# A change to a kernel

A Trainium2 kernel in Tile. Each change is traced through the code before it is run; then its result is given, and at the end why.

## The reference

~~~python
import numpy as np
import jax
import jax.numpy as jnp
def _softmax(x, axis=-1):
    return jax.nn.softmax(x, axis=axis)
def _gelu(x):
    return jax.nn.gelu(x, approximate=True)
def _silu(x):
    return jax.nn.silu(x)
def _sigmoid(x):
    return jax.nn.sigmoid(x)
def _layernorm(x, axis=-1, eps=1e-05):
    m = jnp.mean(x, axis=axis, keepdims=True)
    v = jnp.var(x, axis=axis, keepdims=True)
    return (x - m) / jnp.sqrt(v + eps)
def _scatter_add(tgt, idx, src, axis=0):
    return tgt.at[idx].add(src)
def _segment_sum(src, seg, n):
    return jax.ops.segment_sum(src, seg, n)
kernel_name = 'mk_gnn_resnorm_d1_gnn_r8_3df9fb'
def setup_inputs(seed: int=0):
    np.random.seed(seed)
    _w = jnp.asarray
    def _rec_inputs():
        import jax
        import jax.numpy as jnp
        _gk = jax.random.key(seed)
        x = -0.0006008 + 1.001 * jax.random.normal(jax.random.fold_in(_gk, 1), (6250, 128), jnp.float32)
        src = jax.random.randint(jax.random.fold_in(_gk, 2), (100000,), 0, 6250, jnp.int32)
        dst = jax.random.randint(jax.random.fold_in(_gk, 3), (100000,), 0, 6250, jnp.int32)
        _o = jnp.argsort(dst, stable=True)
        src = src[_o]
        dst = dst[_o]
        edge_attr_128 = 0.000167468 + 1.0002 * jax.random.normal(jax.random.fold_in(_gk, 11), (100000, 128), jnp.float32)
        return (x, src, dst, edge_attr_128)
    x, src, dst, edge_attr_128 = _rec_inputs()
    def _L0_gnn_setup():
        import jax, jax.numpy as jnp
        import numpy as np
        N_NODES = 2500
        N_EDGES = 40000
        D = 128
        LN_EPS = 1e-05
        key = jax.random.key(seed)
        k1, k2, k3, k4 = jax.random.split(key, 4)
        x = jax.random.normal(k1, (N_NODES, D), dtype=jnp.float32)
        edge_index = jax.random.randint(k2, (2, N_EDGES), 0, N_NODES, dtype=jnp.int64)
        edge_attr = jax.random.normal(k3, (N_EDGES, D), dtype=jnp.float32)
        W = jax.random.normal(k4, (3 * D, D), dtype=jnp.float32) / np.sqrt(3 * D)
        b = jnp.zeros((D,), dtype=jnp.float32)
        gamma = jnp.ones((D,), dtype=jnp.float32)
        beta = jnp.zeros((D,), dtype=jnp.float32)
        return {'x': x, 'edge_index': edge_index, 'edge_attr': edge_attr, 'W': W, 'b': b, 'gamma': gamma, 'beta': beta}
    _L0_gnn_all = _L0_gnn_setup()
    _L0_gnn_in = {k: v for k, v in _L0_gnn_all.items() if k in ('W', 'b', 'gamma', 'beta')}
    del _L0_gnn_all
    return {'x': x, 'src': src, 'dst': dst, 'edge_attr_128': edge_attr_128, 'L0_gnn_W': _L0_gnn_in['W'], 'L0_gnn_b': _L0_gnn_in['b'], 'L0_gnn_gamma': _L0_gnn_in['gamma'], 'L0_gnn_beta': _L0_gnn_in['beta']}
def reference(x, src, dst, edge_attr_128, L0_gnn_W, L0_gnn_b, L0_gnn_gamma, L0_gnn_beta):
    import jax
    import jax.numpy as jnp
    def _L0_gnn_ref(x, edge_index, edge_attr, W, b, gamma, beta):
        import jax, jax.numpy as jnp
        import numpy as np
        N_NODES = 2500
        N_EDGES = 40000
        D = 128
        LN_EPS = 1e-05
        row, col = (edge_index[0], edge_index[1])
        msg_in = jnp.concatenate([x[row], x[col], edge_attr], axis=-1)
        h = msg_in @ W + b
        mu = jnp.mean(h, axis=-1, keepdims=True)
        var = jnp.mean(jnp.square(h - mu), axis=-1, keepdims=True)
        h = (h - mu) * jax.lax.rsqrt(var + LN_EPS) * gamma + beta
        msg = jax.nn.relu(h)
        out = jax.ops.segment_sum(msg, row, num_segments=x.shape[0])
        return out
    edge_index = jnp.stack([src, dst])
    x = _layernorm(x + _L0_gnn_ref(x, edge_index, edge_attr_128, L0_gnn_W, L0_gnn_b, L0_gnn_gamma, L0_gnn_beta), axis=-1)
    return x
_drawn_inputs = setup_inputs
def setup_inputs(seed=0):
    import zlib
    import numpy as np
    out = dict(_drawn_inputs(seed))
    spreads = {'L0_gnn_b': (0.0, 0.1), 'L0_gnn_gamma': (1.0, 0.2), 'L0_gnn_beta': (0.0, 0.1)}
    factors = {}
    for name, (base, spread) in spreads.items():
        noise = np.random.default_rng([zlib.crc32(name.encode()), seed]).standard_normal(out[name].shape)
        drawn = base * np.exp(spread * noise) if base else spread * noise
        out[name] = jnp.asarray(drawn.astype(out[name].dtype))
    for name, factor in factors.items():
        out[name] = (out[name] * factor).astype(out[name].dtype)
    return out
~~~

## The kernel

This version passes the check below. Parts that the changes do not touch are left out, as marked.

~~~python
from contextlib import ExitStack
import concourse.bass as bass
import concourse.tile as tile
from concourse import mybir
from concourse._compat import with_exitstack
from concourse.masks import make_identity
F32 = mybir.dt.float32
BF16 = mybir.dt.bfloat16
I32 = mybir.dt.int32
AF = mybir.ActivationFunctionType
ALU = mybir.AluOpType
AX = mybir.AxisListType
P = 128
D = 128
LN_EPS = 1e-5
N = 6250
E = 100000
TILES = 782
LAST = E - (TILES - 1) * P
NB, BN = 50, 125
RUN = 8
# ... lines 22 to 37 stand in the diff
BIG = 1.0e4
def first_tiles():
    out = [0]
    for n, _, _, _ in SPLITS:
        out.append(out[-1] + n)
    assert out[-1] == TILES
    return out
def dram_ap(t, offset, ap):
    return bass.AP(tensor=t.tensor, offset=t.offset + offset, ap=ap)
def col_bc(t, n):
    return t.unsqueeze(2).to_broadcast([t.shape[0], t.shape[1], n])
def row_bc(t, n):
    return t.unsqueeze(1).to_broadcast([t.shape[0], n, t.shape[1]])
def flat(t):
    return t.rearrange("p t d -> p (t d)")
def fast_path(ctx, tc, io, bad_d):
    nc = tc.nc
    first_tile = first_tiles()
    const = ctx.enter_context(tc.tile_pool(name="const", bufs=1))
    dram = ctx.enter_context(tc.tile_pool(name="dram", bufs=1, space=bass.MemoryType.DRAM))
    psum = ctx.enter_context(tc.tile_pool(name="psum", bufs=1, space=bass.MemoryType.PSUM))
    xb_d = [dram.tile([3, hi - lo, D], BF16, name=f"xb_d{k}") for k, (lo, hi) in enumerate(TABLES)]
    drel_d = dram.tile([PIECES, PT * P], BF16, name="drel_d")
    sorted_d = [dram.tile([NB * k * P + n * P, ROW], F32, name=f"sorted{s}")
                for s, (n, k, _, _) in enumerate(SPLITS)]
    tabs = ctx.enter_context(tc.tile_pool(name="tabs", bufs=1))
    place_pool = ctx.enter_context(tc.tile_pool(name="place", bufs=1))
    edge = ctx.enter_context(tc.tile_pool(name="edge", bufs=2))
    early = ExitStack()
    setup = early.enter_context(tc.tile_pool(name="setup", bufs=1))
# ... lines 68 to 93 stand in the diff
    nc.gpsimd.iota(iota_i, pattern=[[1, P]], base=0, channel_multiplier=0)
    part_i = const.tile([P, 1], I32, name="part_i")
    nc.gpsimd.iota(part_i, pattern=[[1, 1]], base=0, channel_multiplier=1)
    ident = const.tile([P, P], F32, name="ident")
    make_identity(nc, ident)
    spare_i = setup.tile([P, TMAX], I32, name="spare_i")
    nc.gpsimd.iota(spare_i, pattern=[[P, TMAX]], base=0, channel_multiplier=1)
    eps = const.tile([P, 1], F32, name="eps")
    nc.vector.memset(eps, LN_EPS)
# ... lines 103 to 128 stand in the diff
    def clear(s, p0, n, queue):
        _, k, f, _ = SPLITS[s]
        parts = 2 * (k * P - f) // RUN
        return queue.dma_start(
            dram_ap(sorted_d[s], 2 * (p0 * k * P + f) * ROW,
                    [[RUN * ROW, parts], [2 * k * P * ROW, n], [1, RUN * ROW]]),
            row_bc(flat(empty[:parts, :, :]), n))
    sgn = const.tile([P, D], F32, name="sgn")
# ... lines 137 to 140 left out
    def signs():
        nc.vector.tensor_scalar(sgn, gamma_bc, 0.0, 2.0, op0=ALU.is_ge, op1=ALU.mult)
        nc.vector.tensor_scalar(sgn, sgn, -1.0, None, op0=ALU.add)
    def weights(j0, j1):
        nc.vector.tensor_reduce(wsum[:, j0:j1], w3[:, j0:j1, :], axis=AX.X, op=ALU.add)
        nc.vector.tensor_scalar(wmean[:, j0:j1], wsum[:, j0:j1], 1.0 / D, None, op0=ALU.mult)
        for j in range(j0, j1):
            nc.vector.scalar_tensor_tensor(w[:, j, :], w3[:, j, :], wmean[:, j:j + 1], sgn,
                                           op0=ALU.subtract, op1=ALU.mult)
    def biases():
        nc.vector.tensor_reduce(wsum[:, 3:4], b_bc.unsqueeze(1), axis=AX.X, op=ALU.add)
        nc.vector.tensor_scalar(wmean[:, 3:4], wsum[:, 3:4], 1.0 / D, None, op0=ALU.mult)
        nc.vector.scalar_tensor_tensor(bias, b_bc, wmean[:, 3:4], sgn, op0=ALU.subtract,
                                       op1=ALU.mult)
    bkt = const.tile([P, TILES], F32, name="bkt")
    bkt_h = const.tile([P, TILES], BF16, name="bkt_h")
    sloc = const.tile([P, TILES], F32, name="sloc")
    src_f = setup.tile([P, TILES], F32, name="src_f")
    def source_blocks(t0, t1):
        c = slice(t0, t1)
        nc.vector.tensor_copy(src_f[:, c], src_i[:, c])
        nc.vector.tensor_scalar(sloc[:, c], src_f[:, c], 0.5, 1.0 / NB, op0=ALU.add, op1=ALU.mult)
        nc.vector.tensor_scalar(sloc[:, c], sloc[:, c], -0.5, MAGIC, op0=ALU.add, op1=ALU.add)
        nc.vector.tensor_scalar(sloc[:, c], sloc[:, c], -MAGIC, None, op0=ALU.add)
        nc.vector.scalar_tensor_tensor(bkt[:, c], sloc[:, c], -float(NB), src_f[:, c],
                                       op0=ALU.mult, op1=ALU.add)
        nc.vector.tensor_copy(bkt_h[:, c], bkt[:, c])
        nc.vector.tensor_scalar(src_f[:, c], bkt[:, c], 0.5, -0.25, op0=ALU.mult, op1=ALU.add)
        nc.vector.tensor_scalar(src_f[:, c], src_f[:, c], MAGIC, None, op0=ALU.add)
        nc.vector.tensor_scalar(src_f[:, c], src_f[:, c], -MAGIC, None, op0=ALU.add)
        for s, (_, k, _, _) in enumerate(SPLITS):
            u0, u1 = max(t0, first_tile[s]), min(t1, first_tile[s + 1])
            if u0 < u1:
                nc.vector.scalar_tensor_tensor(bkt[:, u0:u1], src_f[:, u0:u1],
                                               2.0 * k * P - 2.0, bkt[:, u0:u1],
                                               op0=ALU.mult, op1=ALU.add)
# ... lines 177 to 192 stand in the diff
        nc.vector.tensor_reduce(ends[:, :, 1], dst_f, axis=AX.X, op=ALU.max)
        for h in range(2):
            nc.vector.tensor_scalar(ends[:, h, :], ends[:, h, :], dst_f[:, h, 0:1], None,
                                    op0=ALU.subtract)
        nc.vector.tensor_scalar(ends[:, :, 0], ends[:, :, 0], 0.0, None, op0=ALU.is_lt)
        nc.vector.tensor_scalar(ends[:, :, 1], ends[:, :, 1], WN - 0.5, None, op0=ALU.is_gt)
        for h in range(2):
            nc.vector.tensor_tensor(bad[:HALF, h:h + 1], ends[:, h, 0:1], ends[:, h, 1:2],
                                    op=ALU.add)
# ... lines 202 to 208 stand in the diff
            nc.vector.tensor_scalar(base_t[:, q0:q1], base_f[:, q0:q1], float(lo), float(hi - WN),
                                    op0=ALU.max, op1=ALU.min)
            nc.vector.tensor_scalar(base_c[:, q0:q1], base_t[:, q0:q1], -float(lo), None,
                                    op0=ALU.add)
    def check_bases():
        nc.vector.tensor_tensor(base_t, base_t, base_f, op=ALU.not_equal)
        nc.vector.tensor_reduce(bad[0:1, 3:4], base_t.unsqueeze(1), axis=AX.X, op=ALU.add)
# ... lines 216 to 248 stand in the diff
                if lo <= n0 < hi:
# ... lines 250 to 255 stand in the diff
        nc.vector.memset(r, -1.0)
    def places(s, t0, T):
        cap = SPLITS[s][1] * P
        oh = place_pool.tile([P, NB, TMAX], BF16, name="oh")
        sc = place_pool.tile([P, NB, TMAX], BF16, name="sc")
        far = place_pool.tile([P, NB, TMAX], F32, name="far")
        oh_v, sc_v, far_v = [
# ... lines 263 to 278 stand in the diff
        yield
        nc.vector.tensor_tensor(at, room[s], ps[:, 0:NB], op=ALU.add)
# ... lines 281 to 286 stand in the diff
        for k, (wt, v) in enumerate(((ident_h, sc_v), (ident, far_v))):
            for b in range(0, NB, PG):
                g = min(PG, NB - b)
                nc.tensor.matmul(sums[:, :g * T], wt, flat(v[:, b:b + g, :]),
                                 start=(k == 0 and b == 0), stop=(k == 1 and b + PG >= NB),
                                 skip_group_check=True)
        yield
        pos_t = place_pool.tile([P, TMAX], F32, name="pos")
        pos = pos_t[:, :T]
        nc.vector.tensor_reduce(pos, sums[:, :PG * T].rearrange("p (g t) -> p t g", g=PG),
                                axis=AX.X, op=ALU.add)
        place = place_pool.tile([P, TMAX], F32, name="place")
        nc.vector.scalar_tensor_tensor(place[:, :T], pos, 2.0, bkt[:, t0:t0 + T],
                                       op0=ALU.mult, op1=ALU.add)
        over = place_pool.tile([P, TMAX], F32, name="over")
        nc.vector.tensor_scalar(over[:, :T], pos, cap - 0.5, None, op0=ALU.is_gt)
        other = place_pool.tile([P, TMAX], F32, name="other")
        nc.vector.scalar_tensor_tensor(other[:, :T], spare[:, :T],
                                       float(NB * cap + (t0 - first_tile[s]) * P),
                                       place[:, :T], op0=ALU.add, op1=ALU.subtract)
# ... lines 307 to 312 stand in the diff
            n = place_pool.tile([P, NB], F32, name="n_edges")
            nc.vector.tensor_scalar(n, r, 1.0, None, op0=ALU.add)
            lo = place_pool.tile([P, NB], F32, name="lo")
            nc.vector.tensor_scalar(lo, n, float(f), None, op0=ALU.is_lt)
            nc.vector.scalar_tensor_tensor(lo, n, float(k * P), lo, op0=ALU.is_gt, op1=ALU.add)
            red = place_pool.tile([P, 1], F32, name="red")
            nc.vector.tensor_reduce(red, lo.unsqueeze(1), axis=AX.X, op=ALU.max)
            nc.vector.tensor_tensor(bad[:, 2:3], bad[:, 2:3], red, op=ALU.add)
    HS, DG = 8, 3
    hs_all = [const.tile([P, PT, ROW], F32, name=f"hs{i}") for i in range(HS)]
# ... lines 323 to 344 stand in the diff
        win = edge.tile([P, D], BF16, name="win", bufs=6)
        i = nc.sync.dma_start(win[:3 * WN, :], xb_d[k][:, bass.ds(base, WN), :])
        held["win", q] = win
        return i
    def edge_hot(q):
        if q >= PIECES:
            return
        m = min(PT, TILES - q * PT)
        c0 = q % DG * PT * P
        oh = edge.tile([P, PT * P], BF16, name="ohd", bufs=3)
        nc.vector.tensor_scalar(oh[:, :m * P], held[q // DG][1][:, c0:c0 + m * P], part_w, None,
                                op0=ALU.is_equal)
        held["oh", q] = oh
    def edges(s, q):
        t0 = q * PT
        m = min(PT, TILES - t0)
        c0 = q % DG * PT * P
        eT = held[q // DG][0][:, c0:c0 + m * P]
        oh, win = held.pop(("oh", q)), held.pop(("win", q))
        hs = hs_all[q % HS]
        hp = psum.tile([P, PT, P], F32, name="hp", bufs=2)
        for j in range(m):
            at = slice(j * P, (j + 1) * P)
            nc.tensor.matmul(hp[:, j, :], eT[:, at], w[:, 2, :], start=True, stop=False)
            nc.tensor.matmul(hp[:, j, :], oh[:3 * WN, at], win[:3 * WN, :],
                             start=False, stop=True)
        evict = nc.scalar.copy(hs[:, :m, 0:D], hp[:, :m, :])
        evicts[q] = evict
        with tc.issue_after(evict.ins):
            nc.scalar.copy(hs[:, :m, D], sloc[:, t0:t0 + m])
        for j in range(m):
            t = t0 + j
            parts = P if t < TILES - 1 else LAST
            i = nc.gpsimd.indirect_dma_start(
                out=sorted_d[s][:, :],
                out_offset=bass.IndirectOffsetOnAxis(ap=place_i[:parts, t:t + 1], axis=0),
                in_=hs[:parts, j, :], in_offset=None,
# ... lines 382 to 387 stand in the diff
        late["blk"] = ctx.enter_context(tc.tile_pool(name="blk", bufs=2))
        late["fin"] = ctx.enter_context(tc.tile_pool(name="fin", bufs=2))
    KMAX = max(k for _, k, _, _ in SPLITS)
    MS = 3
    msg_all = [const.tile([P, KMAX, ACW], F32, name=f"msg{i}") for i in range(MS)]
    for m_ in msg_all:
        nc.gpsimd.memset(m_[:, :, D:ACW], 1.0)
    cut = const.tile([P, D], F32, name="cut")
    g2 = const.tile([P, D], F32, name="g2")
    beta2 = const.tile([P, D], F32, name="beta2")
    def cuts():
        t = const.tile([P, D], F32, name="tmp_g")
        nc.vector.tensor_tensor(g2, gamma_bc, sgn, op=ALU.mult)
        nc.vector.tensor_scalar(t, g2, 1.0e-30, None, op0=ALU.max)
        nc.vector.reciprocal(t, t)
        nc.vector.tensor_tensor(t, t, beta_bc, op=ALU.mult)
        nc.vector.tensor_scalar(t, t, -1.0, BIG, op0=ALU.mult, op1=ALU.min)
        nc.vector.tensor_scalar(cut, t, -BIG, None, op0=ALU.max)
        nc.vector.tensor_scalar(t, t, BIG, None, op0=ALU.is_lt)
        nc.vector.tensor_tensor(g2, g2, t, op=ALU.mult)
        nc.vector.tensor_tensor(beta2, beta_bc, t, op=ALU.mult)
    class Block:
        made = 0
        def __init__(self, s, b):
            self.s, self.b, self.k = s, b, SPLITS[s][1]
# ... lines 413 to 423 stand in the diff
                            [[2 * k * ROW, P], [1, 2 * k * ROW]]))
                late["pair"] = pair
            pair = late["pair"]
            self.hl = bass.AP(tensor=pair.tensor, offset=pair.offset + self.b % 2 * ROW,
                              ap=[list(pair.ap[0]), [2 * ROW, k], [1, ROW]])
            self.ohe = blk.tile([P, KMAX, P], F32, name="ohe", bufs=3)
            nc.vector.tensor_tensor(self.ohe[:, :k, :],
                                    self.hl[:, :, D:D + 1].to_broadcast([P, k, P]),
# ... lines 432 to 438 stand in the diff
        def middle(self):
# ... lines 440 to 456 stand in the diff
            std = blk.tile([P, KMAX], F32, name="std")
            nc.scalar.activation(std[:, :k], ss[:, :k], AF.Sqrt, bias=eps, scale=1.0 / D)
            rstd = blk.tile([P, KMAX], F32, name="rstd")
            nc.vector.reciprocal(rstd[:, :k], std[:, :k])
            for (j0, m), sel in zip(self.groups(), sels):
                for j in range(m):
                    nc.vector.scalar_tensor_tensor(self.msg[:, j0 + j, 0:D], sel[:, j, :],
                                                   rstd[:, j0 + j:j0 + j + 1], cut,
                                                   op0=ALU.mult, op1=ALU.max)
        def end(self):
            k, b = self.k, self.b
            pa = psum.tile([P, 512], F32, name="pa")
# ... lines 469 to 473 left out
            else:
                nc.vector.tensor_tensor(acc[:, b, :], acc[:, b, :], pa[:, :ACW], op=ALU.add)
    FG = 5
    def finish(b0):
        fin = late["fin"]
        xs = fin.tile([P, FG, D], F32, name="xs")
        nc.sync.dma_start(flat(xs), io["xblk"][:, b0 * D:(b0 + FG) * D])
        y = fin.tile([P, FG, D], F32, name="y")
        nc.vector.tensor_tensor(y, acc[:, b0:b0 + FG, 0:D], row_bc(g2, FG), op=ALU.mult)
        nc.vector.tensor_tensor(y, y, xs, op=ALU.add)
        st = fin.tile([P, FG, 6], F32, name="fst")
        mv = fin.tile([P, FG, 2], F32, name="fmv")
        for j in range(FG):
            nc.vector.scalar_tensor_tensor(y[:, j, :], beta2, acc[:, b0 + j, D:D + 1], y[:, j, :],
                                           op0=ALU.mult, op1=ALU.add)
            nc.vector.bn_stats(st[:, j, :], y[:, j, :])
            nc.vector.bn_aggr(mv[:, j, :], st[:, j, :])
        std = fin.tile([P, FG], F32, name="fstd")
        nc.scalar.activation(std, mv[:, :, 1], AF.Sqrt, bias=eps)
        rstd = fin.tile([P, FG], F32, name="frstd")
        nc.vector.reciprocal(rstd, std)
        for j in range(FG):
            nc.vector.tensor_scalar(y[:, j, :], y[:, j, :], mv[:, j, 0:1], rstd[:, j:j + 1],
# ... lines 497 to 565 stand in the diff
            return
        if queue:
            x = Block(*queue.pop(0))
            x.begin()
            stage.append(x)
        if len(stage) > 1 or not queue:
            n_mid = [x for x in stage if not hasattr(x, "mid")]
            if n_mid and (len(n_mid) > 1 or not queue):
                n_mid[0].middle()
                n_mid[0].mid = True
        done = [x for x in stage if hasattr(x, "mid")]
        if len(done) > 1 or (done and not queue and len(stage) == len(done)):
            done[0].end()
            stage.remove(done[0])
# ... lines 580 to 608 stand in the diff
                q0 = (i - LAG) * NB // (slots - LAG)
                q1 = (i - LAG + 1) * NB // (slots - LAG)
# ... lines 611 to 624 stand in the diff
    n_done = 0
    while queue or stage:
        step()
        last = [x for x in ended if x.s == n_split - 1]
        while len(last) >= (n_done + 1) * FG:
            finish(n_done * FG)
            n_done += 1
    assert n_done * FG == NB
@with_exitstack
def gnn_resnorm_kernel(ctx, tc, io):
    nc = tc.nc
    keep = ctx.enter_context(tc.tile_pool(name="keep", bufs=1))
    bad_t = keep.tile([1, 1], I32, name="bad_t")
    with ExitStack() as inner:
        fast_path(inner, tc, io, bad_t)
    flag = nc.values_load(bad_t[0:1, 0:1], min_val=0, max_val=1 << 20,
                          skip_runtime_bounds_check_because="a sum of small counts")
    with tc.If(flag > 0):
        with ExitStack() as inner:
            general_path(inner, tc, io)
G_CHUNK = 16
G_GROUP = 4
G_NODES = 8
def general_path(ctx, tc, io):
    nc = tc.nc
    src, dst, ea = io["src"], io["dst"], io["ea"]
    n_rows = -(-(N + P) // P) * P
    zrows = n_rows // P
    const = ctx.enter_context(tc.tile_pool(name="g_const", bufs=1))
    dram = ctx.enter_context(tc.tile_pool(name="g_dram", bufs=1, space=bass.MemoryType.DRAM))
    psum = ctx.enter_context(tc.tile_pool(name="g_psum", bufs=2, space=bass.MemoryType.PSUM))
# ... lines 656 to 658 left out
    groups = [(b0, min(G_NODES, NB - b0)) for b0 in range(0, NB, G_NODES)]
    def by_block(t, b0, n):
        return dram_ap(t, b0 * D, [[NB * D, BN], [D, n], [1, D]])
    x_sb = const.tile([P, NB, D], F32, name="g_x_sb")
    nc.sync.dma_start(flat(x_sb), io["xblk"])
    ident = const.tile([P, P], F32, name="g_ident")
    make_identity(nc, ident)
    wn = const.tile([P, 2, D], F32, name="g_wn")
    nc.scalar.dma_start(wn, io["W"][0:2 * D, :].rearrange("(k p) d -> p k d", p=P))
# ... lines 668 to 678 left out
    before = const.tile([P, P], F32, name="g_before")
    nc.vector.tensor_scalar(before, kmm, 0.0, None, op0=ALU.is_ge)
    spare_i = const.tile([P, 1], I32, name="g_spare_i")
    nc.gpsimd.iota(spare_i, pattern=[[1, 1]], base=N, channel_multiplier=1)
    spare = const.tile([P, 1], F32, name="g_spare")
    nc.vector.tensor_copy(spare, spare_i)
    with tc.tile_pool(name="g_node", bufs=2) as node:
# ... lines 686 to 689 left out
        for b0, n in groups:
            xa = node.tile([P, G_NODES, D], F32, name="g_xa")
            xb = node.tile([P, G_NODES, D], F32, name="g_xb")
            for j in range(n):
                pt = psum.tile([P, G_GROUP, D], F32, name="g_pt")
                nc.tensor.transpose(pt[:, 0, :BN], x_sb[:BN, b0 + j, :], ident[:BN, :BN])
                xT = node.tile([P, D], F32, name="g_xT")
# ... lines 697 to 712 left out
    with tc.tile_pool(name="g_load", bufs=2) as load, tc.tile_pool(name="g_work", bufs=2) as work:
        for e0, parts, n in chunks:
# ... lines 715 to 729 left out
            for j0 in range(0, n, G_GROUP):
# ... lines 731 to 748 left out
                first = work.tile([P, G_GROUP], F32, name="g_first")
# ... lines 750 to 760 left out
                eT = work.tile([P, G_GROUP, P], F32, name="g_eT")
# ... lines 762 to 803 left out
    with tc.tile_pool(name="g_fin", bufs=2) as fin:
# ... lines 805 to 827 left out
def kernel(**inputs):
# ... lines 829 to 838 left out
    xT = xp.reshape(P, NB, D).transpose(2, 1, 0).reshape(D, NB * P)
# ... lines 840 to 843 left out
    srcT = np.pad(src, (0, pad)).reshape(TILES, P).T
    eT = np.pad(ea, ((0, pad), (0, 0))).T
    dstC = np.pad(dst, (0, PIECES * PT * P - E), mode="edge").reshape(PIECES, PT * P)
# ... lines 847 to 854 left out
    io = {k[3:]: nc.dram_tensor(k, v.shape, mybir.dt.from_np(v.dtype), kind="ExternalInput").ap()
          for k, v in arrays.items()}
    io["out"] = nc.dram_tensor("out", (P, NB * D), F32, kind="ExternalOutput").ap()
# ... lines 858 to 861 left out
~~~

## The check

Each version is built for the chip and then run in the instruction-level simulator with its race detector on. The run must end, and the outputs must be finite and agree with the reference within bounds. A version can fail by a data race, a semaphore race, a deadlock, NaN or inf, wrong values, a read of memory that it has not written, or a refusal by the build. The simulator fills memory that was never written with NaN and refuses most reads of bytes that still belong to an earlier tile. Tile gives a tile its slot at its first write; tiles of one tag take their slots in the order in which the code first writes them, while other ready work may be reordered; a deadlock over slots is found when the kernel is built.

## Change 1, to the kernel above

~~~diff
--- before.py
+++ after.py
@@ -22,16 +22,16 @@
 NPAD = 6400
 PT = 4
 WN = 42
-TABLES = [(0, 1024), (512, 6656)]
-FIRST_TABLE = 28
+TABLES = [(0, 512), (0, 1536), (1024, 6656)]
 PIECES = 196
+TABLE_FROM = [0, 13, 40, PIECES]
 HALF = PIECES // 2
-SPLITS = [(160, 4, 312, [16, 48, 48, 48]), (160, 4, 312, [54, 54, 52]), (160, 4, 312, [54, 54, 52]),
-          (160, 4, 312, [54, 54, 52]), (142, 4, 272, [48, 48, 46])]
-TMAX = 54
-PG = 9
+SPLITS = [(208, 5, 424, [8, 24, 56, 60, 60]), (208, 5, 424, [52] * 4), (204, 5, 416, [51] * 4),
+          (162, 4, 316, [54] * 3)]
+EARLY = 22
+TMAX = 60
+PG = 8
 XG = 4
-G = 4
 ROW = 132
 ACW = 130
 MAGIC = 12582912.0
@@ -68,26 +68,28 @@
     proj_pool = early.enter_context(tc.tile_pool(name="proj", bufs=2))
     xT_of = {}
     def load_x(g, k):
-        xT = proj_pool.tile([P, XG * P], F32, name="xT", bufs=4)
+        xT = proj_pool.tile([P, XG * P], F32, name="xT", bufs=3)
         n = min(XG * P, (NPAD if k == 0 else TABLES[-1][1]) - g * XG * P)
         nc.sync.dma_start(xT[:, :n], io[("xT", "xN")[k]][:, g * XG * P:g * XG * P + n])
         xT_of[g, k] = xT
     n0 = SPLITS[0][3][0]
-    src_i = setup.tile([P, TILES], I32, name="src_i")
-    nc.sync.dma_start(src_i[:, :n0], io["srcT"][:, :n0])
-    load_x(0, 1)
-    dst_i = setup.tile([HALF, 2, PT * P], I32, name="dst_i")
-    nc.sync.dma_start(dst_i, io["dstC"])
-    load_x(1, 1)
-    nc.sync.dma_start(src_i[:, n0:], io["srcT"][:, n0:])
     b_bc = const.tile([P, D], F32, name="b_bc")
     gamma_bc = const.tile([P, D], F32, name="gamma_bc")
     beta_bc = const.tile([P, D], F32, name="beta_bc")
     w3 = const.tile([P, 3, D], F32, name="w3")
+    w_in = io["W"].rearrange("(k p) d -> p k d", p=P)
+    src_i = setup.tile([P, TILES], I32, name="src_i")
+    dst_i = setup.tile([HALF, 2, PT * P], I32, name="dst_i")
+    base_i = setup.tile([1, PIECES], I32, name="base_i")
+    nc.scalar.dma_start(w3[:, 1, :], w_in[:, 1, :])
+    nc.sync.dma_start(src_i[:, :n0], io["srcT"][:, :n0])
     nc.scalar.dma_start(gamma_bc, dram_ap(io["gamma"], 0, [[0, P], [1, D]]))
-    nc.scalar.dma_start(w3, io["W"].rearrange("(k p) d -> p k d", p=P))
-    base_i = setup.tile([1, PIECES], I32, name="base_i")
+    load_x(0, 1)
+    nc.scalar.dma_start(dst_i, io["dstC"])
+    nc.sync.dma_start(src_i[:, n0:], io["srcT"][:, n0:])
     nc.scalar.dma_start(base_i, io["base"])
+    nc.scalar.dma_start(w3[:, 2, :], w_in[:, 2, :])
+    nc.scalar.dma_start(w3[:, 0, :], w_in[:, 0, :])
     for t, v in ((b_bc, io["b"]), (beta_bc, io["beta"])):
         nc.scalar.dma_start(t, dram_ap(v, 0, [[0, P], [1, D]]))
     iota_i = const.tile([P, P], I32, name="iota_i")
@@ -103,26 +105,28 @@
     ones_h = const.tile([P, P], BF16, name="ones_h")
     nc.vector.memset(ones_h, 1.0)
     iota_row = const.tile([P, P], F32, name="iota_row")
-    nc.vector.tensor_copy(iota_row, iota_i)
     beside = psum.tile([P, 512], F32, name="beside")
     iota_p, zero_p, at = beside[:, 0:P], beside[:, P:P + 1], beside[:, 2 * P:2 * P + NB]
-    nc.vector.tensor_copy(iota_p, iota_i)
-    nc.vector.memset(zero_p, 0.0)
     part = const.tile([P, 1], F32, name="part")
-    nc.vector.tensor_copy(part, part_i)
     before = const.tile([P, P], BF16, name="before")
-    nc.vector.tensor_scalar(before, iota_row, part, None, op0=ALU.is_gt)
     ident_h = const.tile([P, P], BF16, name="ident_h")
-    nc.vector.tensor_copy(ident_h, ident)
     spare = const.tile([P, TMAX], F32, name="spare")
-    nc.vector.tensor_copy(spare, spare_i)
     part_w = const.tile([P, 1], F32, name="part_w")
     over_w = const.tile([P, 2], F32, name="over_w")
-    nc.vector.tensor_scalar(over_w[:, 0:1], part, WN - 0.5, float(WN), op0=ALU.is_gt, op1=ALU.mult)
-    nc.vector.tensor_scalar(over_w[:, 1:2], part, 2 * WN - 0.5, float(WN), op0=ALU.is_gt,
-                            op1=ALU.mult)
-    nc.vector.tensor_tensor(part_w, part, over_w[:, 0:1], op=ALU.subtract)
-    nc.vector.tensor_tensor(part_w, part_w, over_w[:, 1:2], op=ALU.subtract)
+    def constants():
+        nc.vector.tensor_copy(iota_p, iota_i)
+        nc.vector.tensor_copy(iota_row, iota_i)
+        nc.vector.tensor_copy(part, part_i)
+        nc.vector.memset(zero_p, 0.0)
+        nc.vector.tensor_scalar(before, iota_row, part, None, op0=ALU.is_gt)
+        nc.vector.tensor_copy(spare, spare_i)
+        nc.vector.tensor_scalar(over_w[:, 0:1], part, WN - 0.5, float(WN), op0=ALU.is_gt,
+                                op1=ALU.mult)
+        nc.vector.tensor_scalar(over_w[:, 1:2], part, 2 * WN - 0.5, float(WN), op0=ALU.is_gt,
+                                op1=ALU.mult)
+        nc.vector.tensor_tensor(part_w, part, over_w[:, 0:1], op=ALU.subtract)
+        nc.vector.tensor_tensor(part_w, part_w, over_w[:, 1:2], op=ALU.subtract)
+        nc.vector.tensor_copy(ident_h, ident)
     empty = const.tile([P, RUN, ROW], F32, name="empty")
     nc.gpsimd.memset(empty, 0.0)
     nc.gpsimd.memset(empty[:, :, D:D + 1], 200.0)
@@ -177,16 +181,18 @@
         if t1 == TILES:
             for p0 in range(LAST, P, 32):
                 nc.vector.memset(bkt_h[p0:p0 + 32, TILES - 1:TILES], 99.0)
-    bad = const.tile([P, 4], F32, name="bad")
+    bad = const.tile([P, 5], F32, name="bad")
     nc.vector.memset(bad, 0.0)
     dst_f = setup.tile([HALF, 2, PT * P], F32, name="dst_f")
-    def windows():
-        nc.vector.tensor_copy(flat(dst_f), flat(dst_i))
-        drel = setup.tile([HALF, 2, PT * P], BF16, name="drel")
-        for h in range(2):
-            nc.vector.tensor_scalar(drel[:, h, :], dst_f[:, h, :], dst_f[:, h, 0:1], None,
-                                    op0=ALU.subtract)
-        nc.sync.dma_start(drel_d.rearrange("(p h) e -> p (h e)", h=2), flat(drel))
+    drel = setup.tile([HALF, 2, PT * P], BF16, name="drel")
+    def windows(k):
+        if k == 0:
+            nc.vector.tensor_copy(flat(dst_f), flat(dst_i))
+        else:
+            nc.vector.tensor_scalar(drel[:, k - 1, :], dst_f[:, k - 1, :], dst_f[:, k - 1, 0:1],
+                                    None, op0=ALU.subtract)
+        if k == 2:
+            nc.gpsimd.dma_start(drel_d.rearrange("(p h) e -> p (h e)", h=2), flat(drel))
     def check_windows():
         ends = setup.tile([HALF, 2, 2], F32, name="ends")
         nc.vector.tensor_reduce(ends[:, :, 0], dst_f, axis=AX.X, op=ALU.min)
@@ -202,7 +208,7 @@
     base_f = setup.tile([1, PIECES], F32, name="base_f")
     base_t = setup.tile([1, PIECES], F32, name="base_t")
     base_c = const.tile([1, PIECES], I32, name="base_c")
-    pieces_of = [(0, FIRST_TABLE), (FIRST_TABLE, PIECES)]
+    pieces_of = list(zip(TABLE_FROM, TABLE_FROM[1:]))
     def bases():
         nc.vector.tensor_copy(base_f, base_i)
         for (q0, q1), (lo, hi) in zip(pieces_of, TABLES):
@@ -216,33 +222,35 @@
     xa = tabs.tile([P, NB, 3 * D], BF16, name="xa")
     acc = tabs.tile([P, NB, ACW], F32, name="acc")
     n_proj = [-(-NB // XG), TABLES[-1][1] // (XG * P)]
-    def project_a(g, k):
-        m = min(XG, NB - g * XG) if k == 0 else XG
+    def project(g, k):
+        t0 = g * XG
+        m = min(XG, NB - t0) if k == 0 else XG
         xT = xT_of.pop((g, k))
-        ps = psum.tile([P, 4, P], F32, name="hp", bufs=2)
+        ps = psum.tile([P, XG, P], F32, name=("sel", "tr")[g % 2], bufs=2)
         for j in range(m):
             nc.tensor.matmul(ps[:, j, :], xT[:, j * P:(j + 1) * P], w[:, k, :],
                              start=True, stop=True)
-        xT_of["ps", g, k] = ps
-    def project_b(g, k):
-        t0 = g * XG
-        m = min(XG, NB - t0) if k == 0 else XG
-        ps = xT_of.pop(("ps", g, k))
+        yield
         full = ps[:, :m, :]
         if k == 0:
             o = [xa[:, t0:t0 + m, i * D:(i + 1) * D] for i in range(3)]
-            full_t = proj_pool.tile([P, XG, D], F32, name="full")
+            full_t = proj_pool.tile([P, XG, D], F32, name="full", bufs=2)
             full = full_t[:, :m, :]
             nc.vector.tensor_tensor(full, ps[:, :m, :], row_bc(bias, m), op=ALU.add)
+            yield
         else:
-            xb_t = proj_pool.tile([P, 3, XG, D], BF16, name="xb")
+            xb_t = proj_pool.tile([P, 3, XG, D], BF16, name="xb", bufs=4)
             o = [xb_t[:, i, :, :] for i in range(3)]
         nc.scalar.copy(o[0], full)
-        rest_t = proj_pool.tile([P, XG, D], F32, name="rest")
+        yield
+        rest_t = proj_pool.tile([P, XG, D], F32, name="rest", bufs=2)
         rest = rest_t[:, :m, :]
         nc.vector.tensor_tensor(rest, full, o[0], op=ALU.subtract)
+        yield
         nc.scalar.copy(o[1], rest)
+        yield
         nc.vector.tensor_tensor(o[2], rest, o[1], op=ALU.subtract)
+        yield
         if k == 1:
             n0 = g * XG * P
             for (lo, hi), t in zip(TABLES, xb_d):
@@ -250,6 +258,7 @@
                     nc.sync.dma_start(
                         dram_ap(t, (n0 - lo) * D, [[XG * D, P], [(hi - lo) * D, 3], [1, XG * D]]),
                         xb_t.rearrange("p i t d -> p i (t d)"))
+        yield
     room = [const.tile([P, NB], F32, name=f"room{s}") for s in range(len(SPLITS))]
     place_i = const.tile([P, TILES], I32, name="place_i")
     for r in room:
@@ -263,16 +272,18 @@
             bass.AP(tensor=t.tensor, offset=t.offset, ap=[list(t.ap[0]), [T, NB], [1, T]])
             for t in (oh, sc, far)]
         nc.vector.tensor_tensor(oh_v, row_bc(bkt_h[:, t0:t0 + T], NB),
-                                col_bc(iota_p[:, :NB], T),
-                                op=ALU.is_equal)
+                                col_bc(iota_p[:, :NB], T), op=ALU.is_equal)
+        yield
         nc.vector.tensor_tensor_scan(flat(sc_v), flat(oh_v),
                                      zero_p.to_broadcast([P, NB * T]), 0.0,
                                      op0=ALU.add, op1=ALU.max)
+        yield
         end = place_pool.tile([P, NB + 1], F32, name="end")
         nc.vector.memset(end[:, 0:1], 0.0)
         nc.vector.tensor_copy(end[:, 1:], sc_v[:, :, T - 1])
         cnt = place_pool.tile([P, NB], BF16, name="cnt")
         nc.vector.tensor_tensor(cnt, end[:, 1:], end[:, :NB], op=ALU.subtract)
+        yield
         ps = psum.tile([P, 512], F32, name="pa")
         nc.tensor.matmul(ps[:, 0:NB], before, cnt, start=True, stop=True)
         nc.tensor.matmul(ps[:, NB:2 * NB], ones_h, cnt, start=True, stop=True)
@@ -281,6 +292,7 @@
         nc.vector.tensor_tensor(room[s], room[s], ps[:, NB:2 * NB], op=ALU.add)
         nc.vector.tensor_tensor(at, at, end[:, :NB], op=ALU.subtract)
         nc.vector.tensor_tensor(far_v, oh_v, col_bc(at, T), op=ALU.mult)
+        yield
         nc.vector.tensor_tensor(sc_v, sc_v, oh_v, op=ALU.mult)
         yield
         sums = psum.tile([P, 512], F32, name="pa")
@@ -307,6 +319,10 @@
         nc.vector.tensor_tensor(other[:, :T], other[:, :T], over[:, :T], op=ALU.mult)
         nc.vector.tensor_tensor(place_i[:, t0:t0 + T], place[:, :T], other[:, :T], op=ALU.add)
         yield
+    def check_early():
+        n = place_pool.tile([P, NB], F32, name="n_edges")
+        nc.vector.tensor_scalar(n, room[0], SPLITS[0][2] - 0.5, None, op0=ALU.is_gt)
+        nc.vector.tensor_reduce(bad[:, 4:5], n.unsqueeze(1), axis=AX.X, op=ALU.max)
     def check_rooms():
         for s, r in enumerate(room):
             _, k, f, _ = SPLITS[s]
@@ -323,22 +339,24 @@
     for h in hs_all:
         nc.gpsimd.memset(h[:, :, D:ROW], 0.0)
     held, evicts = {}, {}
-    def edge_loads(q):
+    def edge_loads(q, queue=None):
         if q % DG or q >= PIECES:
             return
         t0 = q * PT
         g = min(DG, PIECES - q)
         eT = edge.tile([P, DG * PT * P], F32, name="eT", bufs=2)
-        cols = min(g * PT * P, (TILES - t0) * P)
-        nc.sync.dma_start(eT[:, :cols], io["eT"][:, t0 * P:t0 * P + cols])
         db = edge.tile([P, DG * PT * P], BF16, name="db", bufs=2)
-        nc.sync.dma_start(db[:, :g * PT * P],
-                          dram_ap(drel_d, q * PT * P, [[0, P], [1, g * PT * P]]))
+        for n in ([(0, g)] if q else [(i, 1) for i in range(g)]):
+            c0, c1 = n[0] * PT * P, min((n[0] + n[1]) * PT * P, (TILES - t0) * P)
+            nc.sync.dma_start(eT[:, c0:c1], io["eT"][:, t0 * P + c0:t0 * P + c1])
+            c1 = (n[0] + n[1]) * PT * P
+            (nc.sync if q else nc.gpsimd).dma_start(
+                db[:, c0:c1], dram_ap(drel_d, t0 * P + c0, [[0, P], [1, c1 - c0]]))
         held[q // DG] = (eT, db)
     def edge_window(q):
         if q >= PIECES:
             return
-        k = int(q >= FIRST_TABLE)
+        k = sum(q >= x for x in TABLE_FROM[1:])
         base = nc.values_load(base_c[0:1, q:q + 1], engines=[mybir.EngineType.SP],
                               min_val=0, max_val=TABLES[k][1] - TABLES[k][0] - WN,
                               skip_runtime_bounds_check_because="kept inside the table")
@@ -382,6 +400,9 @@
             )
             tc.declare_no_dep(i.ins, group=f"scatter{s}", reason="rows of different edges")
             tc.add_to_no_dep_group(f"scatter{s}", i.ins)
+            if q < EARLY:
+                tc.declare_no_dep(i.ins, group="clear", reason="see check_early")
+                tc.add_to_no_dep_group("early", i.ins)
     late = {}
     def open_late():
         early.close()
@@ -413,11 +434,11 @@
             self.msg = msg_all[Block.made % MS]
             Block.made += 1
         def groups(self):
-            return [(j0, min(G, self.k - j0)) for j0 in range(0, self.k, G)]
+            return [(0, self.k)] if self.k <= PT else [(0, 3), (3, self.k - 3)]
         def begin(self):
             blk, k = late["blk"], self.k
             if self.b % 2 == 0:
-                pair = blk.tile([P, 2 * KMAX, ROW], F32, name="hl", bufs=3)
+                pair = blk.tile([P, 2 * KMAX, ROW], F32, name="hl", bufs=2)
                 nc.sync.dma_start(
                     flat(pair[:, :2 * k, :]),
                     dram_ap(sorted_d[self.s], self.b * k * P * ROW,
@@ -432,7 +453,7 @@
                                     row_bc(iota_p, k), op=ALU.is_equal)
             self.ohn = blk.tile([P, KMAX, P], BF16, name="ohn", bufs=3)
             for j0, m in self.groups():
-                tr = psum.tile([P, G, P], F32, name="tr", bufs=2)
+                tr = psum.tile([P, PT, P], F32, name="tr", bufs=2)
                 for j in range(m):
                     nc.tensor.transpose(tr[:, j, :], self.ohe[:, j0 + j, :], ident)
                 nc.scalar.copy(self.ohn[:, j0:j0 + m, :], tr[:, :m, :])
@@ -440,17 +461,23 @@
             blk, k = late["blk"], self.k
             ss = blk.tile([P, KMAX], F32, name="ss")
             sq = blk.tile([P, P], F32, name="sq")
-            sels = []
+            sels, at_end = [], self.s == n_split - 1
             for j0, m in self.groups():
-                sel = psum.tile([P, G, P], F32, name="sel", bufs=2)
+                sel = psum.tile([P, PT, P], F32, bufs=2,
+                                name="hp" if at_end and (self.b + j0) % 2 else "sel")
                 sels.append(sel)
-                nc.tensor.matmul(sel[:, :m, :], ident, self.hl[:, j0:j0 + m, 0:D],
-                                 start=True, stop=False)
+                rows = self.hl[:, j0:j0 + m, 0:D]
+                on_pe = j0 == 0
+                if on_pe:
+                    nc.tensor.matmul(sel[:, :m, :], ident, rows, start=True, stop=False)
                 for j in range(m):
                     for i in range(3):
                         nc.tensor.matmul(sel[:, j, :], self.ohn[:, j0 + j, :],
                                          xa[:, self.b, i * D:(i + 1) * D],
-                                         start=False, stop=(j == m - 1 and i == 2))
+                                         start=not on_pe and i == 0,
+                                         stop=(j == m - 1 and i == 2) if on_pe else i == 2)
+                if not on_pe:
+                    nc.vector.tensor_tensor(sel[:, :m, :], sel[:, :m, :], rows, op=ALU.add)
                 for j in range(m):
                     nc.scalar.activation(sq, sel[:, j, :], AF.Square,
                                          accum_out=ss[:, j0 + j:j0 + j + 1])
@@ -497,69 +524,76 @@
                                     op0=ALU.subtract, op1=ALU.mult)
         nc.sync.dma_start(io["out"][:, b0 * D:(b0 + FG) * D], flat(y))
     n_split = len(SPLITS)
-    def place_parts(s):
-        out, t = [], first_tile[s]
-        for T in SPLITS[s][3]:
-            out.append(lambda t=t, T=T: places(s, t, T))
-            t += T
-        assert t == first_tile[s + 1]
-        return out
     def run(g, n=1):
         for _ in range(n):
             next(g, None)
-    first = places(0, 0, n0)
+    n_step = 8
+    pieces = []
+    for s in range(n_split):
+        t = first_tile[s]
+        for T in SPLITS[s][3]:
+            pieces.append((t / PT, places(s, t, T)))
+            t += T
+        assert t == first_tile[s + 1]
     order = ExitStack()
     order.enter_context(tc.manual_schedule(engines={
         mybir.EngineType.PE, mybir.EngineType.DVE, mybir.EngineType.Activation,
         mybir.EngineType.SP}))
-    for p0 in range(0, NB // 2, 5):
-        clear(0, p0, 5, nc.gpsimd)
-    source_blocks(0, n0)
+    constants()
     signs()
     weights(1, 2)
-    project_a(0, 1)
-    run(first)
+    groups = [project(0, 1)]
+    run(groups[0])
+    first, second = pieces[0][1], pieces[1][1]
+    source_blocks(0, n0)
+    load_x(1, 1)
+    windows(0)
+    run(groups[0], 2)
+    windows(1)
     load_x(2, 1)
-    load_x(3, 1)
-    windows()
+    run(groups[0], 1)
+    windows(2)
     edge_loads(0)
-    project_b(0, 1)
-    project_a(1, 1)
-    run(first, 2)
+    run(groups[0], 2)
     bases()
-    project_b(1, 1)
-    weights(2, 3)
-    run(first, 2)
     for q in range(3):
         edge_window(q)
-    edge_loads(3)
+    load_x(3, 1)
+    run(first, 4)
+    weights(2, 3)
+    groups.append(project(1, 1))
+    run(groups[1], 2)
+    run(first, 2)
     edge_hot(0)
+    run(first)
+    run(groups[1])
+    groups.append(project(2, 1))
+    run(groups[2], 2)
+    source_blocks(n0, 8 * n0)
+    run(first)
     edge_hot(1)
-    source_blocks(n0, TILES)
-    weights(0, 1)
-    biases()
-    place_steps = []
-    for s in range(n_split):
-        t = first_tile[s]
-        for T in SPLITS[s][3]:
-            if t:
-                g = places(s, t, T)
-                if s == 0:
-                    place_steps += [(t + T * k / 4, g, 1) for k in range(4)]
-                else:
-                    place_steps += [(t, g, 2), (t + T / 2, g, 2)]
-            t += T
-        assert t == first_tile[s + 1]
-    side_x = []
-    todo = [(g, 1) for g in range(2, n_proj[1])] + [(g, 0) for g in range(n_proj[0])]
-    for i, x in enumerate(todo):
-        side_x.append(lambda x=x: project_a(*x))
-        def rest(x=x, ahead=todo[i + 2:i + 3]):
-            project_b(*x)
-            for y in ahead:
-                load_x(*y)
-        side_x.append(rest)
-    side_x += [check_windows, check_bases, cuts]
+    run(second, 3)
+    run(groups[1])
+    run(groups[2])
+    todo = [(g, 1) for g in range(3, n_proj[1])] + [(g, 0) for g in range(n_proj[0])]
+    loads = todo[1:]
+    others = {1: lambda: source_blocks(8 * n0, TILES // 2),
+              3: lambda: source_blocks(TILES // 2, TILES),
+              4: lambda: weights(0, 1), 5: biases, 10: check_early, 44: check_windows,
+              45: check_bases, 46: cuts, 48: lambda: open_late()}
+    steps_at = {}
+    for n, (want, g) in enumerate(pieces):
+        if n == 0:
+            continue
+        if n == 1:
+            at_slots = [0, 0, 0, 1, 1]
+        elif want <= first_tile[1] / PT + 1:
+            at_slots = [int(want) - n_step - (2 if n == 2 else 4) + i for i in range(n_step)]
+            at_slots = [max(1, x) for x in at_slots]
+        else:
+            at_slots = [int(want) - 12] * 5 + [int(want) - 7] * 3
+        for x in at_slots:
+            steps_at.setdefault(x, []).append(g)
     queue = []
     def step():
         if not queue and not stage:
@@ -580,29 +614,40 @@
             ended.append(done[0])
     stage, ended = [], []
     LAG = 5
-    n_x, done_x = len(side_x), 0
+    cleared = {s: 0 for s in range(n_split)}
+    def clear_pairs(s, n):
+        for p0 in range(cleared[s], min(cleared[s] + n, NB // 2)):
+            i = clear(s, p0, 1, nc.sync)
+            if s == 0:
+                tc.declare_no_dep(i.ins, group="early", reason="see check_early")
+                tc.add_to_no_dep_group("clear", i.ins)
+            cleared[s] = p0 + 1
     for s, (n_tiles, _, _, _) in enumerate(SPLITS):
         p0, p1 = first_tile[s] // PT, -(-first_tile[s + 1] // PT)
         slots = p1 - p0
         for i in range(slots):
             q = p0 + i
-            edge_loads(q + 4)
+            for g in groups:
+                run(g)
+            edge_loads(q + 3)
             w_in = edge_window(q + 3)
             edge_hot(q + 2)
             edges(s, q)
-            if s + 1 < n_split and 5 <= i < 5 + NB // 2:
+            if s == 0:
+                if todo and (q % 3 if todo[0][1] else q % 2 == 0):
+                    groups = groups[-5:] + [project(*todo.pop(0))]
+                    run(groups[-1])
+                    if loads:
+                        load_x(*loads.pop(0))
+                if q in others:
+                    others[q]()
+                if 2 <= i:
+                    clear_pairs(0, 2)
+            if s + 1 < n_split and i >= slots - 30:
                 with tc.issue_after(w_in.ins):
-                    clear(s + 1, i - 5, 1, nc.sync)
-            ahead = min(16 + 12 * (q + 1), 64 + 5.2 * (q - 3)) if q > 3 else 16 + 12 * (q + 1)
-            while place_steps and place_steps[0][0] <= ahead:
-                run(*place_steps.pop(0)[1:])
-            if s == 0:
-                want = min(n_x, int(1.4 * (i + 1)))
-                for _ in range(want - done_x):
-                    side_x.pop(0)()
-                done_x = want
-            if s == 0 and not side_x and not late:
-                open_late()
+                    clear_pairs(s + 1, 1)
+            for g in steps_at.pop(q, []):
+                run(g)
             if s > 0 and i == LAG:
                 queue += [(s - 1, b) for b in range(NB)]
             if s > 0 and i >= LAG:
@@ -611,14 +656,16 @@
                 for _ in range(q1 - q0):
                     step()
         if s == 0:
+            assert not todo and late
             order.close()
+    assert not steps_at and all(cleared[s] == NB // 2 for s in cleared)
     check_rooms()
     total = psum.tile([P, 512], F32, name="pa")
     ones_f = const.tile([P, 1], F32, name="ones_f")
     nc.vector.memset(ones_f, 1.0)
-    nc.tensor.matmul(total[0:1, 0:4], ones_f, bad, start=True, stop=True)
+    nc.tensor.matmul(total[0:1, 0:5], ones_f, bad, start=True, stop=True)
     bad_n = const.tile([1, 1], F32, name="bad_n")
-    nc.vector.tensor_reduce(bad_n, total[0:1, 0:4].unsqueeze(1), axis=AX.X, op=ALU.add)
+    nc.vector.tensor_reduce(bad_n, total[0:1, 0:5].unsqueeze(1), axis=AX.X, op=ALU.add)
     nc.vector.tensor_copy(bad_d, bad_n)
     ended.clear()
     queue += [(n_split - 1, b) for b in range(NB)]
~~~

### Trace

1. Hunks in order.
 - Constants: `TABLES` has three entries, `TABLE_FROM`, four `SPLITS` (k=5,5,5,4), `EARLY`, TMAX 60, PG 8.
 - Loads: `xT` bufs 3, `w3` in thirds, `dst_i` on the Activation queue.
 - `constants()` is deferred.
 - `bad` has 5 columns; `windows(k)` is split and its DMA moves to gpsimd.
 - `project` is a generator using PSUM tags `sel`/`tr`.
 - `places` has 8 segments; `check_early` is new.
 - `edge_loads` loads piece by piece at q=0; scatters with q<22 skip the order against clears.
 - Block: groups (0,3),(3,2), `hl` bufs 2, a DVE add into `sel`, tag `hp` at the end.
 - Driver: new slot tables, clears for split 0 inside the loop.

2. Counts. 208+208+204+162 = 782. Parts: 8+24+56+60+60 = 208, 4·52 = 208, 4·51 = 204, 3·54 = 162. `first_tile` = 0, 208, 416, 620, 782; /4 gives 0, 52, 104, 155, 196 rounded up, so no piece straddles splits. In `places`, PG·T = 480 ≤ 512 columns, one bank. Scan totals reach 60, exact in BF16. Clear parts: 2·216/8 = 54, 54, 2·224/8 = 56, 2·196/8 = 49, all exact.

3. Capacities. A bucket expects 532 edges in splits 0 and 1, 522 in split 2, 413 in split 3; the bounds 424..640, 416..640 and 316..512 lie more than four deviations away. Spare rows start at NB·cap and `sorted_d` has n·P of them.

4. Are the windows inside their tables? The base grows about 32 nodes a piece. q=12: about 384, limit 512−42 = 470. q=39: about 1248, limit 1494. q=40: about 1280, above 1024. q=195: about 6240, limit 6614. `k = sum(q >= x ...)` gives 0, 1, 2 and matches `pieces_of`.

5. Are tables written before the first read traced? `project(0,1)` runs 1+2+1+2 = 6 segments; the sixth holds the DMA, before `edge_window(0)`. Table 1 needs groups 0..2: group 1 has had 4 segments before the loop, group 2 three, so their DMAs come at q=1 and q=2; the first read is `edge_window(13)` at q=10. Table 2 needs groups 2..12: groups 3..12 start at q=1,2,4,5,7,8,10,11,13,14, group 12's DMA at q=19, and `edge_window(40)` comes at q=37.

6. Could rotating setup tiles deadlock under the fixed order?
 - `xT`, 3 slots: `load_x(3,1)` takes group 0's slot, whose matmuls were issued earlier; later loads follow one group start each.
 - `xb`, 4 slots: group g writes at q_g+1; group g−4's DMA is at q_(g−4)+5 = q_g−1.
 - `rest`, 2 slots: write at q_g+2 for k=1 and at q_g+3 for k=0, group g−2's last read at q_g+1 at the latest.
 - `full`: k=0 groups start at 16,18,...,40; write at q_g+1, earlier last read at q_g−1.
 - `sel`/`tr`: each is read by segment 3 and rotates over about four groups.
 Every slot wait points backwards in the code.

7. `groups[-5:] + [...]` drops a generator only after six newer ones, at least 9 slots for the k=1 groups started in the loop. Six or seven segments are done by then.

8. Do two `places` generators overlap on `oh` or `pa` (one slot each)? First: 4+2+1+1 = 8. Second: 3, then `[0,0,0,1,1]`. Third: want 8 gives `[1,1,1,1,2,3,4,5]`, appended after the second's entries of slot 1. Then 10..17, 25..32, 40..47. Later ones: 53×5 and 58×3, through 170×5 and 175×3. No overlap. `pa` is written in segment 4 and read in 5, written in 7 and read in 8; the 5/3 split leaves no `pa` tile open across a Block's `end`. Each part finishes before its edges: 47 < 52, 58 < 65, 175 < 182.

9. Source blocks: (0,8), (8,64) before `run(second,3)` on tiles 8..31. The third part reads 32..87 at slot 1, after `others[1]` wrote 64..390. Tiles 391.. come at q=3. `weights(0,1)` at q=4 and `biases` at 5 precede k=0 projections at q=16. `constants()` precedes the uses of `iota_p`, `part_w`, `before`, `spare` and `ident_h`.

10. Edge loads. `db` reads `t0 * P + c0`, the old offset. `windows(1)` and `windows(2)` fill both halves of `drel` before the DMA; piece 2p+h matches. `edge_loads(q+3)` at q=0 loads 3..5; `edge_hot(3)` runs at q=1. The load for 6 at q=3 reuses slot 0 after `edges(0,2)`.

11. Early scatters against clears: is the missing order harmful? Clears run at q=2..14, two pairs each, and touch only positions ≥424. Scatters q<22 cover tiles <88, about 225 edges a bucket, so they touch other bytes. `check_early` at q=10 sees `room[0]` after the third part (updated at slot 2) and before the fourth (begun after `others`, slot 10), exactly tiles <88. Scatters q≥22 declare only their scatter group, so their edge to the clears stays in the request. How the builder keeps a clear in its history past exempt scatters is not printed; this is the residual risk. For later splits, `i >= slots - 30` gives 30 slots for 25 pairs, before that split's scatters.

12. `open_late` at q=48: `check_windows` 44 and `check_bases` 45 are the last setup readers. The last projection starts at 40 and issues its final work at 45. `todo` is empty at 40, so the assertion holds.

13. SBUF in bytes, 32-byte rounding, with the left-out `w`, `bias`, `wsum`, `wmean` taken as 2112: const 52224, tabs 64416, place 25888, edge 23040, keep 32, together 165600. Setup 19200; proj 6144+4096+4096+12288 = 26624. Total 211424 against about 208 KiB. It fits by about 1,400, subject to those unseen lines. The late pools need about 34 KB of the about 47,200 left. PSUM: `beside`, `pa`, 2 `hp`, 2 `sel`, 2 `tr` = 8 banks.

14. Block with k=5. Group (3,2) has no identity matmul; each j uses `start` at i=0 and `stop` at i=2. The Trainium skill's PSUM page says a first matmul clears bits over the whole bank, not data; each j is complete before the next starts, so nothing is lost. The DVE add has one PSUM input (`sel`), one SBUF input (`rows`), and an F32 PSUM output: legal. Two `sel` tiles fit bufs 2. In split 3, k=4 gives one group; `hp` has the same shape and all edges are traced.

15. `hl` bufs 2: at `begin(b)`, b even, the live pairs are (b−2,b−1), waiting for `middle(b-1)`, and the new one. The pair before is finished with `middle(b-3)`. Across a split, blocks 48 and 49 remain while 0 begins: again two pairs. `ohe` needs three and has three.

16. `bad[:, 4:5]` is zeroed by the memset and summed by `total[0:1, 0:5]`; the flag should stay 0 on these inputs.

17. Weighing: no slot cycle, late write or illegal operand appears. The riskiest new access is the unordered clear beside early scatters, closed by `if q < EARLY:` with the f=424 bound. Next comes SBUF space, with little slack. The forecast is a pass.

Verdict before the run: it passes the check (chance of passing: 77 in 100).

### Result

The version passed the check. It also gave the right result on a Trainium2 chip.

## Why change 1 passed

A near version produced NaN or inf:

~~~text
NonfiniteError: drel_d_70 has 65536 nan elements, 100%
~~~

From that version to this one:

~~~diff
--- before.py
+++ after.py
@@ -551,8 +551,8 @@
     run(groups[0], 2)
     windows(1)
-    edge_loads(0)
     load_x(2, 1)
     run(groups[0], 1)
     windows(2)
+    edge_loads(0)
     run(groups[0], 2)
     bases()
~~~

The easiest break is the first read of `drel_d`. The change splits `windows` into three calls, and its only write of that DRAM tile, `nc.gpsimd.dma_start(drel_d.rearrange(...), flat(drel))`, now sits under `if k == 2:`. `edge_loads(0)` reads it into `db` through `dram_ap(drel_d, t0 * P + c0, [[0, P], [1, c1 - c0]])`. In this version the driver runs `windows(2)`, then `edge_loads(0)`, so the read is traced after the write and gets a dependency on it.

The near version called `edge_loads(0)` between `windows(1)` and `windows(2)`. Its message, `drel_d_70 has 65536 nan elements, 100%`, fits one piece's broadcast read: 128 partitions times 512 elements. Every element was unwritten. The code gives the two orders and the message shows the NaN. A read takes its wait from writes traced before it, so a later write cannot serve it. Sharing the gpsimd queue would not help: in the near version the read was called before the write, so a queue that kept that order would still run the read first.

The other new risk is `declare_no_dep` between clears and early scatters. Clears of split 0 start at position 424 of each bucket. Scatters with `q < EARLY` cover tiles below 88, about 225 edges a bucket, and `check_early` flags a `room[0]` value above 423.5; `room` starts at -1, so that value is the last position used in the bucket, one less than its count.

The trace in hindsight. Step 11 decided the riskiest new access, and its bytes are disjoint as claimed. Step 10 came near the real risk but established only that both halves of `drel` precede the write; it never set `edge_loads(0)` against `windows(2)`, the order whose reversal gave NaN.

One step is false. Step 11: "two pairs each" for q=2..14. That would be 26 pairs; `NB // 2` is 25, so q=14 clears one.

The pass settles step 11's doubt about clears staying ordered with scatters of q≥22, as far as the race detector goes, and step 13's space sum, which rested on left-out tiles. Step 15's `hl` count also rested partly on the left-out lines of `end`. The chip's right result was separately reported.

To carry over. When a helper that writes a DRAM tile is split into stages, find the stage that holds the write and check that the first reader is called after that stage, not merely after the earlier ones.
